# A change to a kernel

A Trainium2 kernel in raw Bass. Each change is traced through the code before it is run; then its result is given, and at the end why.

## The inputs

From the reference program:

~~~python
kernel_name = 'mk_adj_preln_d4_adj_r2_0abb9e'
~~~

The reference program's inputs, by name, type and shape:

~~~text
x: float32 [2048, 128]
adj: float32 [2048, 2048]
L0_gnn_W: float32 [128, 128]
L0_gnn_b: float32 [128]
L1_gnn_W1: float32 [64, 128]
L1_gnn_W2: float32 [64, 64]
L1_gnn_W3: float32 [64, 128]
L1_gnn_U1: float32 [2, 128, 128]
L1_gnn_U2: float32 [2, 128, 128]
L1_gnn_ln_g: float32 [128]
L1_gnn_ln_b: float32 [128]
L2_gnn_W: float32 [128, 128]
L3_gnn_weight: float32 [128, 128]
L3_gnn_bias: float32 [128]
~~~

## The kernel

This version passes the check below. Parts that the changes do not touch are left out, as marked.

~~~python
from contextlib import ExitStack, contextmanager
import numpy as np
import concourse.bass as bass
from concourse import mybir
ALU = mybir.AluOpType
ACT = mybir.ActivationFunctionType
AX = mybir.AxisListType
F32 = mybir.dt.float32
I32 = mybir.dt.int32
U8 = mybir.dt.uint8
P = 128
N = 2048
NT = N // P
DA = 64
BK = 512
G = BK // P
NB = NT // G
STEPS = 2
TOP_P = 0.9
LN_EPS = 1e-5
CLIP0 = 0.02
Z90 = 1.2816
D90 = 0.1755
BEND = 8.0
REACH = 1.2
REACH_HI = 1.95
SOFT = (40.0, 20.0)
AHEAD = 7.0
ROUNDING = 2e-5
LEAN = 0.2
UNIT = 2 * P
UNITS = N // UNIT
UNITS_IN = (4, 2, 2, 0, 4, 2, 2, 0)
COLUMNS = tuple(range(8)) + (0, 1, 3, 4, 5, 6, 7, 2)
HALF = NT // 2
ABOVE = 1.0001
TOP = 8
TIE = 8
UNSURE = 4
WINDOW = 32
SETS = 8
MAXNORM = float(np.float32(1.0 - 1e-5))
CLIP = float(np.float32(1.0 - 1e-7))
ATANH_MAXNORM = 0.5 * float(np.log((1.0 + MAXNORM) / (1.0 - MAXNORM)))
TINY = 1e-15
W1T, W3T, W2T, U1T, U2T, L2WT, L3WT = 0, 1, 2, 3, 5, 7, 8
B0, LNG, LNB, B3 = 0, 1, 2, 3
class Steps:
    def __init__(self, eng, sem):
        self.eng, self.sem, self.base, self.n = eng, sem, 0, 0
    def put(self, ins):
        ins.then_inc(self.sem, 1)
        self.n += 1
    def wait(self, back=0):
        self.eng.wait_ge(self.sem, self.base + self.n - back)
    def __call__(self, ins):
        self.put(ins)
        self.wait()
    def settle(self):
        self.eng.sem_inc(self.sem, 1)
        self.n += 1
    @contextmanager
    def loop(self, i, trips, each):
        at = self.base + self.n
        self.base, self.n = at + i * each, 0
        yield
        assert self.n == each, (self.n, each)
        self.base, self.n = at + trips * each, 0
def over(ap, shape):
    return ap.unsqueeze(2).to_broadcast(shape)
def gnn_kernel(nc, x, adj, W0, b0, W1, W2, W3, U1, U2, ln_g, ln_b, L2W, L3W, b3, out):
    x_rows = x.rearrange("(t p) c -> p t c", p=P)
    out_rows = out.rearrange("(t p) c -> p t c", p=P)
    adj_tiles = adj.rearrange("(t p) j -> p t j", p=P)
    keep_x1 = nc.dram_tensor("keep_x1", [N, P], F32).ap().rearrange("(t p) c -> p t c", p=P)
    keep_z = nc.dram_tensor("keep_z", [N, P], F32).ap().rearrange("(t p) c -> p t c", p=P)
    keep_at = nc.dram_tensor("keep_at", [UNITS * P, NT * UNIT], F32).ap()\
        .rearrange("(u p) (j c) -> p u j c", p=P, c=UNIT)
    deg_dram = nc.dram_tensor("keep_degrees", [NT, P], F32).ap()
    with ExitStack() as ctx:
        def sb(name, shape, dt=F32):
            return ctx.enter_context(nc.sbuf_tensor(name, shape, dt))
        def sem(name):
            return ctx.enter_context(nc.semaphore(name))
        AT = sb("AT", [P, UNITS, NT, UNIT])
        row = AT[:, :, :, :].rearrange("p u j c -> p (u j c)").rearrange("p (r n) -> p r n", n=N)
        EA = sb("EA", [P, G, N])
        EB = row[:, 0:G, :]
        K = sb("K", [P, NT, P])
        hr = sb("hr", [P, NT, P])
        R = sb("R", [P, NT, P])
        XT = sb("XT", [P, N])
        XR = XT[:, :].rearrange("p (t c) -> p t c", c=P)
        keys = K[0:DA, :, :].rearrange("p t c -> p (t c)")
        ST = [sb(f"ST{i}", [P, BK]) for i in range(2)]
        T = sb("T", [P, G, P])
        WT = sb("WT", [P, 9, P])
        BC = sb("BC", [P, 4, P])
        ident = sb("ident", [P, P])
        W0s = XT[:, 0:P]
        cands = [row[:, 12 + k, :] for k in range(G)]
        tied = row[:, 10, :]
        act_junk = [row[:, 8, 3 * BK:4 * BK].bitcast(U8), BC[:, :, :].rearrange("p m c -> p (m c)").bitcast(U8)]
        slab = AT[:, 2, :, :]
        Xf = row[:, 11, :].rearrange("p (t c) -> p t c", c=P)
        unit_st = [row[:, 8, 2 * BK + q * UNIT:2 * BK + (q + 1) * UNIT] for q in range(2)]
        tops = [row[:, 9, (m + 1) * BK:(m + 1) * BK + SETS * G * TOP].rearrange("p (k e) -> p k e", k=G)
                for m in range(2)]
        lists = row[:, 9, 3 * BK:4 * BK]
        L, LS = [lists[:, m * G * WINDOW:(m + 1) * G * WINDOW].rearrange("p (k e) -> p k e", k=G) for m in range(2)]
        CUT, MK = [row[:, 9, m * BK + BK // 2:m * BK + BK // 2 + G * (WINDOW - 1)].rearrange("p (k e) -> p k e", k=G)
                   for m in (1, 2)]
        V, CU = [lists[:, BK // 2 + m * G * TOP:BK // 2 + (m + 1) * G * TOP].rearrange("p (k e) -> p k e", k=G)
                 for m in range(2)]
        junks = [row[:, 10, k * BK:(k + 1) * BK].bitcast(U8) for k in range(G)]
        xa_rows = row[:, 6, :].rearrange("p (t c) -> p t c", c=P)
        xaT = row[:, 7, :]
        stg = [row[:, 8, i * BK:(i + 1) * BK] for i in range(2)]
        xa2T = row[:, 9, 0:BK]
        M = EA[:, 2, :].rearrange("p (t c) -> p t c", c=P)
        z1r = EA[:, 3, :].rearrange("p (t c) -> p t c", c=P)
        xs = EA[:, 1, 0:BK]
        hs = EA[:, 1, BK:2 * BK]
        U = EA[:, 0, :].rearrange("p (t c) -> p t c", c=P)
        rs = sb("rs", [P, NT])
# ... lines 126 to 136 left out
        Z = sb("Z", [P, 2, G])
# ... lines 138 to 142 left out
        soft, num, den, pa, pb, ahead, seen8, after, f_old = [se[:, m, :] for m in range(9)]
# ... lines 144 to 154 left out
        dn = sb("dn", [P, G], I32)
        uf = sb("uf", [P, G])
        ne = sb("ne", [P, G])
        bi = sb("bi", [P, 1], I32)
        s4 = sb("s4", [P, 6, G])
        clip = sb("clip", [P, 3])
        fl = sb("fl", [P, 32], I32)
        ft = sb("ft", [P, 32], I32)
        ones = sb("ones", [P, WINDOW])
        Sk = sb("Sk", [P, G])
        rS = sb("rS", [P, 2, G])
        h3_rows = [T, U[:, 3 * G:4 * G, :]]
        kept_pos = [U[:, G * (q + 1):G * (q + 2), :] for q in range(2)]
        hy = EA[:, 1, 2 * BK:2 * BK + 12 * NT].rearrange("p (m t) -> p m t", t=NT)
        sqj = EA[:, 3, 0:BK].rearrange("p (k c) -> p k c", c=P)
        hm = EA[:, 1, 2 * BK + 12 * NT:2 * BK + 13 * NT].bitcast(I32)
        PS = ctx.enter_context(nc.psum_tensor("PS", [P, 8, BK], F32))
        def bank(b):
            return PS[:, b, :]
        def halves(b):
            return PS[:, b, :].rearrange("p (a c) -> p a c", c=UNIT)
        def rows(b):
            return PS[:, b, :].rearrange("p (k c) -> p k c", c=P)
        names = """in_x in_small ident_ok expo_ok wt_t wt_ok nat_sum at_t at_out pw_in pw_out h_ready h_t h_st
            s_mm s_out nd_ok deg_t deg_s deg_d1 deg_d2 y_ok ps_mm ps_st ps_t ps_u ps_row ps_z z_dma
            sums x1_dma late_in dve_steps act_steps pool_steps k_mm k_out t1_mm t1_out q_mm q_out
            logits_ok negmax_ok exp_ok round_steps kept_ok e_turned e_copied ex_mm ex_ok
            ex_turned exT_ok z_mm z_ok m_mm h2_ok m_st m_t xc_ok xc_t xc_st xc_mm h3_ok h3_t h3_st
            mx_mm mx_sb af_in af_out out_ok bc_dma root_ok z_summed h3_sq mx_sq
            sure_steps ksum_ok mean_mm mean_ok lnz_ok gap_ok guess_steps guess_ok
            cs_ok at_saved un_half un_st un_t un_row un_pr un_z th_ok sum_ok roots_ok fin_sq bias_ok h2_t h2_st hw_mm x2_ok"""
        (in_x, in_small, ident_ok, expo_ok, wt_t, wt_ok, nat_sum, at_t, at_out, pw_in, pw_out,
         h_ready, h_t, h_st, s_mm, s_out, nd_ok, deg_t, deg_s, deg_d1, deg_d2, y_ok, ps_mm, ps_st,
         ps_t, ps_u, ps_row, ps_z, z_dma, sums, x1_dma, late_in, dve_steps, act_steps, pool_steps,
         k_mm, k_out, t1_mm, t1_out, q_mm, q_out, logits_ok, negmax_ok, exp_ok, round_steps,
         kept_ok, e_turned, e_copied, ex_mm, ex_ok, ex_turned, exT_ok, z_mm, z_ok,
         m_mm, h2_ok, m_st, m_t, xc_ok, xc_t, xc_st, xc_mm, h3_ok, h3_t, h3_st, mx_mm, mx_sb, af_in,
         af_out, out_ok, bc_dma, root_ok, z_summed, h3_sq, mx_sq, sure_steps,
         ksum_ok, mean_mm, mean_ok, lnz_ok, gap_ok, guess_steps, guess_ok,
         cs_ok, at_saved, un_half, un_st, un_t, un_row, un_pr, un_z, th_ok, sum_ok, roots_ok, fin_sq, bias_ok, h2_t, h2_st, hw_mm, x2_ok) = [sem(n) for n in names.split()]
        slab_in = [sem(f"slab_in{i}") for i in range(2)]
        nat_in = [sem(f"nat_in{i}") for i in range(G)]
        nat_eb = [sem(f"nat_eb{i}") for i in range(G)]
        at_back = [sem(f"at_back{i}") for i in range(NB)]
        out_done = [sem(f"out_done{i}") for i in range(2)]
        one_from = {"pe": (s_mm, h_t, ps_t, xc_mm, mx_mm, h3_t),
                    "act": (h_st, s_out, ps_st, mx_sb), "dve": (ps_row,)}
        def start_at_one(eng, name):
            for s in one_from[name]:
                eng.sem_inc(s, 1)
        BOTH = (0, NB)
        MEANS = P
        LN_ROOTS = 5 * NB + 3
        ORDER = (1, 2, 3, 0)
        def natural(t):
            s = t % (2 * G)
            return EA[:, s, :] if s < G else EB[:, s - G, :]
        def natural_in(t):
            s = t % (2 * G)
            return (nat_in[s], 16 * (NB + 1 + t // (2 * G))) if s < G else (nat_eb[s - G], 16 * (1 + t // (2 * G)))
        def half(gi, k):
            return 4 * (k % 2) if gi in BOTH else 0
        def sums_by(gi, m=0):
            return 2 * ((2 * G - 1) * (gi - gi // NB - 1) + G * m)
        block = ctx.enter_context(nc.Block())
        raw = hr
        small = [(W0s, W0), (BC[:, B0, :], b0.unsqueeze(0).to_broadcast([P, P])), (raw[0:DA, 0, :], W1),
                 (raw[0:DA, 1, :], W3), (raw[0:DA, 2, 0:DA], W2), (raw[:, 3, :], U1[0]), (raw[:, 4, :], U1[1]),
                 (raw[:, 5, :], U2[0]), (raw[:, 6, :], U2[1]), (raw[:, 7, :], L2W), (raw[:, 8, :], L3W)]
        def blk_tiles(i):
            return bass.ds(i * G, G)
        @block.sync
        def _(sp):
# ... lines 228 to 236 left out
            sp.wait_ge(deg_s, 1)
            sp.dma_start(deg_dram, ST[1][0:NT, 0:P]).then_inc(deg_d1, 16)
            sp.wait_ge(deg_d1, 16)
            sp.wait_ge(at_t, 4 * NT)
# ... lines 241 to 243 left out
            with sp.Fori(0, UNITS) as u:
                sp.dma_start(keep_at[:, bass.ds(u, 1), :, :], AT[:, bass.ds(u, 1), :, :]).then_inc(at_saved, 16)
            with sp.Fori(0, NB) as i:
                sp.wait_ge(h_ready, NB + i + 1)
                sp.dma_start(keep_x1[:, blk_tiles(i), :], K[:, blk_tiles(i), :]).then_inc(x1_dma, 16)
            sp.wait_ge(at_saved, 16 * UNITS)
            sp.wait_ge(cs_ok, 1)
            sp.wait_ge(ps_mm, NB)
            for u in range(2 * UNITS + 1):
                if u < 2 * UNITS:
                    c = COLUMNS[u]
                    for h in range(2):
                        if u > 0:
                            sp.wait_ge(un_half, 2 * u + h - 1)
                        sp.dma_start(slab[:, h * HALF:(h + 1) * HALF, :], keep_at[:, c, h * HALF:(h + 1) * HALF, :])\
                          .then_inc(slab_in[h], 16)
                if 0 < u <= UNITS:
                    c = u - 1
                    q = c % 2
                    sp.wait_ge(un_z, u)
                    sp.dma_start(keep_z[:, 2 * c:2 * c + 2, :], T[:, 2 * q:2 * q + 2, :]).then_inc(z_dma, 16)
            sp.wait_ge(z_dma, UNITS * 16)
            def back(u):
                sp.dma_start(AT[:, u, :, :], keep_at[:, u, :, :]).then_inc(at_back[u // 2], 16)
            def natural_load(t):
                sp.dma_start(natural(t), adj_tiles[:, t, :]).then_inc(natural_in(t)[0], 16)
            sp.wait_ge(exp_ok, 2 * NT)
            sp.wait_ge(x1_dma, 16 * NB)
            sp.dma_start(K[:, :, :], keep_x1).then_inc(late_in, 16)
            sp.wait_ge(kept_ok, 2 * NB - 1)
            sp.dma_start(z1r, keep_z).then_inc(late_in, 16)
            for t in range(G):
                if t == G - 1:
                    sp.wait_ge(z_summed, 1)
                natural_load(t)
            sp.wait_ge(sum_ok, sums_by(2 * NB - 1, 1) + 2 * (G - 1))
            for n, src in ((1, ln_g), (2, ln_b), (3, b3)):
                sp.dma_start(BC[:, n, :], src.unsqueeze(0).to_broadcast([P, P])).then_inc(bc_dma, 16)
# ... lines 282 to 296 left out
            sp.wait_ge(m_mm, NT)
            back(0)
            back(1)
            for b in range(NB):
                sp.wait_ge(out_ok, b + 1)
                sp.dma_start(out_rows[:, b * G:(b + 1) * G, :], kept_pos[b % 2]).then_inc(out_done[b % 2], 16)
            for q in range(2):
                sp.wait_ge(out_done[q], 16 * NB // 2)
        @block.gpsimd
        def _(pool):
            pool.memset(ident[:, :], 0.0).then_inc(pool_steps, 1)
            pool.wait_ge(pool_steps, 1)
            pool.affine_select(out=ident[:, :], in_=ident[:, :], compare_op=ALU.not_equal, fill=1.0, base=0,
                               pattern=[[-1, P]], channel_multiplier=1).then_inc(ident_ok, 1)
            pool.memset(ex[:, 0, :], -0.5).then_inc(expo_ok, 1)
            pool.memset(ex[:, 1, :], 0.5).then_inc(expo_ok, 1)
            pool.wait_ge(ident_ok, 1)
            pool.wait_ge(expo_ok, 2)
            def power(dst, src, e, n, count):
                pool.wait_ge(pw_in, count)
                pool.tensor_tensor(dst, src, ex[:, e, 0:n], ALU.pow).then_inc(pw_out, 1)
            with pool.Fori(0, NB) as i:
                power(sm[:, 3, :], sm[:, 2, :], 0, G, i + 1)
            n = NB
            power(Dn[:, :], rs[:, :], 0, NT, n + 1)
            power(ndr[:, :], nd[:, :], 0, NT, n + 2)
            n += 2
            with pool.Fori(0, NB) as i:
                power(sm[:, 3, :], sm[:, 2, :], 0, G, n + 1 + i)
            n += NB
            power(esc[:, :], cs[:, :], 1, NT, n + 1)
            n += 1
            for gi in range(STEPS * NB):
                pool.wait_ge(exp_ok, G * gi + G)
                if gi > 1:
                    pool.wait_ge(kept_ok, gi - 1)
                pool.tensor_tensor(sZ[:, gi % 2, :], Z[:, gi % 2, :], ex[:, 1, 0:G], ALU.pow).then_inc(root_ok, 1)
                if gi == 2 * NB - 1:
                    pool.wait_ge(late_in, 2 * 16)
                    pool.wait_ge(un_z, 2 * UNITS)
                    pool.tensor_tensor(XR, XR, z1r, ALU.add).then_inc(z_summed, 1)
                    pool.wait_ge(z_summed, 1)
                    pool.tensor_tensor(XR, XR, hr[:, :, :], ALU.add).then_inc(z_summed, 1)
            with pool.Fori(0, NB) as i:
                for q in range(2):
                    power(sm[:, 3 + 2 * q, :], sm[:, 2 + 2 * q, :], 0, G, n + 1 + q + 2 * i)
            n += 2 * NB
            with pool.Fori(0, NB) as i:
                power(sm[:, 3, :], sm[:, 2, :], 0, G, n + 1 + i)
            n += NB
            pool.wait_ge(bias_ok, 1)
            pool.tensor_tensor(hy[:, 5, :], hy[:, 2, :], ex[:, 1, 0:NT], ALU.pow).then_inc(roots_ok, 1)
            for c0, c1, done in ((G, NT, NT - G), (0, G, NT)):
                pool.wait_ge(h3_sq, done)
                pool.wait_ge(mx_sq, done)
                pool.tensor_tensor(hy[:, 3:5, c0:c1], hy[:, 0:2, c0:c1],
                                   ex[:, 1, 0:2 * (c1 - c0)].rearrange("p (a b) -> p a b", a=2), ALU.pow)\
                    .then_inc(roots_ok, 1)
            power(hy[:, 3, :], hy[:, 0, :], 1, NT, n + 1)
            n += 1
            for b in range(NB):
                pool.wait_ge(fin_sq, G * (b + 1))
                power(sm[:, 2:4, :].rearrange("p a b -> p (a b)"), sm[:, 0:2, :].rearrange("p a b -> p (a b)"),
                      1, 2 * G, n + 1 + b)
        @block.tensor
        def _(pe):
            def turn(dst, src):
                p = src.shape[0]
                return pe.transpose(dst, src, ident[0:p, 0:p])
            start_at_one(pe, "pe")
            pe.wait_ge(ident_ok, 1)
            with pe.Fori(0, NB) as i:
                for s in range(G):
# ... lines 370 to 383 left out
                    if s == 3:
# ... lines 385 to 387 left out
                        for k in range(4):
                            mm = pe.matmul(bank(1)[:, k * P:(k + 1) * P], ST[0][:, k * P:(k + 1) * P], W0s,
                                           start=True, stop=True)
                        mm.then_inc(s_mm, 1)
            pe.wait_ge(at_out, 4 * NT + 4)
            turn(bank(4)[:, 0:DA], raw[0:DA, 0, :])
# ... lines 394 to 401 left out
            def passes(p, left, unit_diagonal):
                def rows_out(b, q):
                    pe.wait_ge(ps_st, 1 + NB * p + b + 1)
                    pe.wait_ge(ps_row, 1 + NB * p + b)
                    for k in range(4):
                        tr = turn(bank(6)[:, k * P:(k + 1) * P], ST[q][:, k * P:(k + 1) * P])
                    tr.then_inc(ps_t, 1)
                for i in range(NB // 2):
                    for q in range(2):
                        b = 2 * i + q
                        pe.wait_ge(ps_st, 1 + NB * p + 2 * i)
                        for j in range(NT):
# ... lines 414 to 420 left out
                            if q == 1 and j == 3:
                                rows_out(2 * i, 0)
                        mm.then_inc(ps_mm, 1)
                    rows_out(2 * i + 1, 1)
            def unit_sums(u):
                p, c = u // UNITS, COLUMNS[u]
                if u == UNITS:
                    pe.wait_ge(un_row, UNITS)
                if u > 0:
                    pe.wait_ge(un_st, u)
                    pe.wait_ge(un_row, min(u, UNITS))
                left = hr if p == 0 else Xf
                for j in range(NT):
# ... lines 434 to 437 left out
                    if j == HALF - 1:
                        mm.then_inc(un_half, 1)
                    if j == 0:
                        for k in range(2):
                            pe.matmul(bank(6)[:, (2 + k) * P:(3 + k) * P], left[:, 2 * c + k, :], ident[:, :],
                                      start=False, stop=False)
                mm.then_inc(un_half, 1)
            def unit_rows(u):
                p, c = u // UNITS, COLUMNS[u]
                st = unit_st[u % 2]
                pe.wait_ge(un_st, u + 1)
                if p == 0:
                    for k in range(2):
                        tr = turn(bank(6)[:, (2 + k) * P:(3 + k) * P], st[:, k * P:(k + 1) * P])
                    tr.then_inc(un_t, 1)
                if u > 0:
                    pe.wait_ge(un_z, u)
                for k in range(2):
                    mm = pe.matmul(bank(7)[:, (2 + k) * P:(3 + k) * P], st[:, k * P:(k + 1) * P], WT[:, U1T + p, :],
                                   start=True, stop=True)
                mm.then_inc(un_pr, 1)
            pe.wait_ge(wt_ok, 6)
            pe.wait_ge(y_ok, 1)
# ... lines 461 to 470 left out
            def units_by(gi):
                return sum(UNITS_IN[:gi])
            def queries(step, g):
# ... lines 474 to 482 left out
                if g == 2:
                    issued += min(G, UNITS_IN[NB * step])
                if issued > 0:
                    pe.wait_ge(un_z, issued)
                pe.matmul(bank(7)[0:DA, :], WT[:, W1T, 0:DA], src[:, g * BK:(g + 1) * BK], start=True, stop=True)\
                  .then_inc(t1_mm, 1)
                pe.wait_ge(t1_out, gi + 1)
                pe.matmul(bank(7)[0:DA, :], WT[0:DA, W2T, 0:DA], ST[0][0:DA, :], start=True, stop=True)\
                  .then_inc(q_mm, 1)
            def means(step, g):
                gi = NB * step + g
                pe.wait_ge(q_out, gi + 1)
                pe.wait_ge(ksum_ok, step + 1)
                if gi > 0:
                    pe.wait_ge(mean_ok, gi)
                for k in range(G):
                    mm = pe.matmul(bank(6)[:, MEANS + G * (gi % 2) + k:MEANS + G * (gi % 2) + k + 1],
                                   ST[1][0:DA, k * P:(k + 1) * P], ksum[0:DA, :], start=True, stop=True)
                mm.then_inc(mean_mm, 1)
            def logits(step, g, k):
                gi = NB * step + g
                pe.wait_ge(q_out, gi + 1)
                if gi in BOTH:
                    used = G * gi + k - 1 if k > 1 else G * gi
                else:
                    used = G * gi + k
                if used > 0:
                    pe.wait_ge(exp_ok, used)
                if gi in BOTH and k == 1:
                    pe.wait_ge(mean_ok, gi + 1)
                for n in range(4):
                    mm = pe.matmul(bank(half(gi, k) + n), ST[1][0:DA, k * P:(k + 1) * P],
                                   keys[:, n * BK:(n + 1) * BK],
                                   start=True, stop=True)
                mm.then_inc(logits_ok, 1)
            def unit(step, g, u, early=False):
                pe.wait_ge(mean_ok, NB * step + (2 if early else min(g + 3, NB)))
                if step + g > 0:
                    pe.wait_ge(z_ok, G * (NB * step + g))
                unit_sums(u)
                unit_rows(u)
            def result_turned(step, g, k):
                gi = NB * step + g
                c = G * gi + k
                pe.wait_ge(ex_ok, c + 1)
                if c > 0:
                    pe.wait_ge(z_ok, c)
                pe.wait_ge(q_out, min(gi + 3, NB * (step + 1)))
                src = xa_rows[:, G * g + k, :] if step == 0 else T[:, k, :]
                turn(bank(7)[:, 0:P], src).then_inc(ex_turned, 1)
            def projected(step, g, k):
                pe.wait_ge(exT_ok, G * (NB * step + g) + k + 1)
                aT = xaT[:, (G * g + k) * P:(G * g + k + 1) * P] if step == 0 else xa2T[:, k * P:(k + 1) * P]
                mm = pe.matmul(bank(7)[:, P:2 * P], aT, WT[:, U2T + step, :], start=True, stop=(step == 0))
                if step == 1:
                    mm = pe.matmul(bank(7)[:, P:2 * P], ident[:, :], R[:, G * g + k, :], start=False, stop=True)
                mm.then_inc(z_mm, 1)
            def attend(step, g, k, between=None):
                gi = NB * step + g
                left = hr if step == 0 else xa_rows
                if k == 0:
                    pe.wait_ge(kept_ok, gi + 1)
                    pe.wait_ge(mean_ok, min(gi + 3, NB * (step + 1)))
                    pe.wait_ge(un_st, units_by(gi + 1))
                    pe.wait_ge(un_z, units_by(gi + 1))
                c = G * gi + k
                def turns(b):
                    u = 4 * c + b
                    if u > 1:
                        pe.wait_ge(e_copied, u - 1)
                    elif u == 0:
                        pe.wait_ge(ps_st, 1 + NB)
                    for n in range(4):
                        j = 4 * b + n
                        tr = turn(bank(4 + b % 2)[:, n * P:(n + 1) * P], cands[k][:, j * P:(j + 1) * P])
                    tr.then_inc(e_turned, 1)
                def mults(b):
                    u = 4 * c + b
                    pe.wait_ge(e_copied, u + 1)
                    if b == 0 and c > 0:
                        pe.wait_ge(ex_ok, c)
                    for n in range(4):
                        j = 4 * b + n
                        mm = pe.matmul(bank(6)[:, 0:P], stg[b % 2][:, n * P:(n + 1) * P], left[:, j, :],
                                       start=(j == 0), stop=(j == NT - 1))
                    mm.then_inc(ex_mm, 1)
                turns(0)
                turns(1)
# ... lines 571 to 625 left out
            def multiplied(t):
                here, count = natural_in(t)
                pe.wait_ge(here, count)
                pe.wait_ge(h2_ok, t // G + 1)
                for n in range(4):
                    mm = pe.matmul(bank(n), hr[:, t, :], natural(t)[:, n * BK:(n + 1) * BK],
                                   start=(t == 0), stop=(t == NT - 1))
                mm.then_inc(m_mm, 1)
            def two_products(t):
                multiplied(t)
                multiplied(t + 1)
# ... lines 637 to 639 left out
            for b in range(NB):
# ... lines 641 to 645 left out
                for k in range(4):
                    tr = turn(bank(4 + b)[:, k * P:(k + 1) * P], hr[:, b * G + k, :])
                tr.then_inc(h2_t, 1)
            for n in range(NB):
                pe.wait_ge(m_st, n + 1)
                pe.wait_ge(h2_st, n + 1)
                for k in range(4):
                    mm = pe.matmul(bank(4 + n)[:, k * P:(k + 1) * P], ST[n % 2][:, k * P:(k + 1) * P],
                                   WT[:, L2WT, :], start=True, stop=True)
                mm.then_inc(m_t, 1)
            def own_part(b):
                for k in range(4):
                    mm = pe.matmul(bank(b)[:, k * P:(k + 1) * P], XT[:, (b * G + k) * P:(b * G + k + 1) * P],
                                   WT[:, L2WT, :], start=True, stop=True)
                mm.then_inc(hw_mm, 1)
            def combined(i, part):
                q = i % 2
                if part == 0:
                    pe.wait_ge(ps_st, 1 + NB + i + 1)
                    pe.wait_ge(ps_row, 1 + NB + i)
                    for k in range(4):
                        tr = turn(bank(6)[:, k * P:(k + 1) * P], ST[q][:, k * P:(k + 1) * P])
                    tr.then_inc(ps_t, 1)
                elif part == 1:
                    pe.wait_ge(h3_ok, i + 1)
                    pe.wait_ge(x2_ok, NB)
                    for k in range(4):
                        tr = turn(bank(1)[:, k * P:(k + 1) * P], h3_rows[q][:, k, :])
                    tr.then_inc(h3_t, 1)
                else:
                    pe.wait_ge(h3_st, 1 + i)
                    pe.wait_ge(mx_sb, 1 + i)
                    for k in range(4):
                        mm = pe.matmul(bank(2)[:, k * P:(k + 1) * P], hs[:, k * P:(k + 1) * P], WT[:, L3WT, :],
                                       start=True, stop=True)
                    mm.then_inc(mx_mm, 1)
            PARTS = {1: 0, 11: 1, 14: 2}
            for i in range(NB):
# ... lines 684 to 686 left out
                for j in range(NT):
# ... lines 688 to 693 left out
                    if i > 0 and j in PARTS:
                        combined(i - 1, PARTS[j])
                mm.then_inc(ps_mm, 1)
            for part in range(3):
                combined(NB - 1, part)
            def last_rows(b):
                q = b % 2
                pe.wait_ge(ps_st, 1 + 2 * NB + b + 1)
                if b > 1:
                    pe.wait_ge(ps_row, 1 + 2 * NB + b - 1)
                    pe.wait_ge(fin_sq, G * (b - 1))
                for k in range(4):
                    tr = turn(bank(6 + q)[:, k * P:(k + 1) * P], ST[q][:, k * P:(k + 1) * P])
                tr.then_inc(ps_t, 1)
            for b in range(NB):
                pe.wait_ge(ps_st, 1 + 2 * NB + b - 1)
                for j in range(NT):
# ... lines 711 to 714 left out
                    if b > 0 and j == 3:
                        last_rows(b - 1)
                mm.then_inc(ps_mm, 1)
            last_rows(NB - 1)
        @block.scalar
        def _(act):
            def settle():
                act.sem_inc(act_steps, 1)
            def copy(dst, src):
                return act.activation(dst, src, ACT.Copy)
# ... lines 725 to 729 left out
            with act.Fori(0, NB) as i:
                for s in range(G):
# ... lines 732 to 737 left out
                    if s == 2:
                        act.wait_ge(h_t, 1 + i + 1)
                        act.wait_ge(s_mm, 1 + i)
                        copy(ST[0][:, :], bank(0)).then_inc(h_st, 1)
                    if s == 3:
                        act.wait_ge(s_mm, 1 + i + 1)
                        settle()
                        copy(R[:, blk_tiles(i), :], rows(1)).then_inc(s_out, 1)
            act.wait_ge(wt_t, 1)
            copy(WT[:, 0, 0:DA], bank(4)[:, 0:DA]).then_inc(wt_ok, 1)
            copy(WT[:, 1, 0:DA], bank(4)[:, P:P + DA]).then_inc(wt_ok, 1)
            copy(WT[0:DA, 2, 0:DA], bank(4)[0:DA, 2 * P:2 * P + DA]).then_inc(wt_ok, 1)
            copy(WT[:, 3, :], bank(4)[:, 3 * P:4 * P]).then_inc(wt_ok, 1)
            copy(WT[:, 4:8, :], rows(5)).then_inc(wt_ok, 1)
            copy(WT[:, 8, :], bank(6)[:, 0:P]).then_inc(wt_ok, 1)
            act.wait_ge(deg_t, 1)
            copy(ST[1][0:NT, 0:P], bank(2)[0:NT, 0:P]).then_inc(deg_s, 1)
            def block_out(p, i, q, waits):
                b = 2 * i + q
                act.wait_ge(ps_mm, NB * p + b + 1)
                for s, v in waits:
                    act.wait_ge(s, 1 + v + 2 * i)
                copy(ST[q][:, :], bank(4 + q)).then_inc(ps_st, 1)
            act.wait_ge(deg_d1, 16)
            with act.Fori(0, NB // 2) as i:
# ... lines 763 to 772 left out
            for b in range(NB):
                act.wait_ge(h_t, 1 + NB + b + 1)
                copy(XT[:, b * BK:(b + 1) * BK], bank(b)).then_inc(h_st, 1)
            def queries(step, g):
                gi = NB * step + g
                act.wait_ge(t1_mm, gi + 1)
                copy(ST[0][0:DA, :], bank(7)[0:DA, :]).then_inc(t1_out, 1)
                act.wait_ge(q_mm, gi + 1)
                copy(ST[1][0:DA, :], bank(7)[0:DA, :]).then_inc(q_out, 1)
            def unit_sums(u):
                act.wait_ge(un_half, 2 * u + 2)
                if u > 1:
                    act.wait_ge(un_pr, u - 1)
                copy(unit_st[u % 2], bank(6)[:, 2 * P:4 * P]).then_inc(un_st, 1)
            def unit_rows(u):
                p, c = u // UNITS, COLUMNS[u]
                if p == 0:
                    act.wait_ge(un_t, u + 1)
                    for k in range(2):
                        j = 2 * c + k
                        o = act.activation(Xf[:, j, :], bank(6)[:, (2 + k) * P:(3 + k) * P], ACT.Copy,
                                           scale=ri[:, j:j + 1])
                    o.then_inc(un_row, 1)
                act.wait_ge(un_pr, u + 1)
                if p == 0 and u > 1:
                    act.wait_ge(z_dma, 16 * (u - 1))
                for k in range(2):
                    j = 2 * c + k
                    o = act.activation(T[:, 2 * (u % 2) + k, :] if p == 0 else XR[:, j, :], bank(7)[:, (2 + k) * P:(3 + k) * P], ACT.Copy,
                                       scale=ri[:, j:j + 1])
                o.then_inc(un_z, 1)
            def unit(u):
                unit_sums(u)
                unit_rows(u)
            def exponential(step, g, k):
                gi = NB * step + g
                E = EA if g % 2 == 0 else EB
# ... lines 810 to 812 left out
                if k == 0 and gi == 1:
                    act.wait_ge(at_saved, 16 * UNITS)
                act.wait_ge(negmax_ok, G * gi + k + 1)
                b = half(gi, k)
# ... lines 817 to 822 left out
            def guess(step, g):
                gi = NB * step + g
                act.wait_ge(gap_ok, gi + 1)
                act.activation(width, gap, ACT.Ln, scale=2.0).then_inc(guess_steps, 1)
                act.wait_ge(guess_steps, 2 * gi + 1)
                act.activation(width, width, ACT.Exp, scale=0.5).then_inc(guess_steps, 1)
                act.activation(e_top, top_ln, ACT.Exp)
                act.wait_ge(guess_steps, 2 * gi + 2)
                act.activation(e_width, width, ACT.Exp, scale=-Z90).then_inc(guess_ok, 1)
            def sums_below(step, g, m, tiles):
                gi = NB * step + g
                E = EA if g % 2 == 0 else EB
                th = guesses[g % 2][:, 0, :]
                n = sums_by(gi, m)
                act.wait_ge(th_ok, 2 * (gi - gi // NB - 1) + m + 1)
                n += 2 * tiles[0]
                for k in tiles:
# ... lines 840 to 847 left out
                def result_out(k):
                    c = G * gi + k
                    act.wait_ge(ex_turned, c + 1)
                    dst = xaT[:, (G * g + k) * P:(G * g + k + 1) * P] if step == 0 else xa2T[:, k * P:(k + 1) * P]
                    copy(dst, bank(7)[:, 0:P]).then_inc(exT_ok, 1)
                    act.wait_ge(z_mm, c + 1)
                    copy(R[:, G * g + k, :], bank(7)[:, P:2 * P]).then_inc(z_ok, 1)
# ... lines 855 to 888 left out
                    def unit_next():
                        nonlocal u
                        if u < last:
                            unit(u)
                            u += 1
# ... lines 894 to 950 left out
            def function(dst, src, f, n, **k):
                act.wait_ge(af_in, n)
                act.activation(dst, src, f, **k).then_inc(af_out, 1)
            def logs(n):
                function(hy[:, 8, :], hy[:, 7, :], ACT.Ln, n, bias=1.0)
                function(hy[:, 9, :], hy[:, 7, :], ACT.Ln, n, scale=-1.0, bias=1.0)
# ... lines 957 to 973 left out
        def _(dve):
            v = Steps(dve, dve_steps)
            GP = [P, G, P]
            def tt(o, x0, x1, op):
                return dve.tensor_tensor(o, x0, x1, op)
            def ts(o, x0, s1, op1, s2=None, op2=None):
                return dve.tensor_scalar(o, x0, s1, s2, op1, op2) if op2 is not None else \
                    dve.tensor_scalar(o, x0, s1, None, op1)
            def stt(o, x0, s, op0, x1, op1, **k):
                return dve.scalar_tensor_tensor(out=o, in0=x0, scalar=s, in1=x1, op0=op0, op1=op1, **k)
            def total(o, x0, op=ALU.add):
                return dve.tensor_reduce(o, x0, AX.X, op)
            def centred(dst, src):
                v.settle()
                v(total(sm[:, 0, :], src))
                v(ts(sm[:, 1, :], sm[:, 0, :], 1.0 / P, ALU.mult))
                v(tt(dst, src, over(sm[:, 1, :], GP), ALU.subtract))
            def variance(c, sq, q=0):
                v(tt(sq, c, c, ALU.mult))
                v(total(sm[:, 0, :], sq))
                ts(sm[:, 2 + 2 * q, :], sm[:, 0, :], 1.0 / P, ALU.mult, LN_EPS, ALU.add).then_inc(pw_in, 1)
            def scaled(c, count, q=0):
                dve.wait_ge(pw_out, count)
                v(tt(c, c, over(sm[:, 3 + 2 * q, :], GP), ALU.mult))
            def normed(src, sq, count):
                centred(T[:, :, :], src)
                variance(T[:, :, :], sq)
                scaled(T[:, :, :], count)
# ... lines 1002 to 1037 left out
            def edges(j):
                col = AT[:, :, bass.ds(j, 1), :].rearrange("p u j c -> p u (j c)")
                v(stt(junk0, col, 1.0, ALU.mult, degrees, ALU.mult, accum_out=es[:, bass.ds(j, 1)]))
            EARLY = 4
# ... lines 1042 to 1073 left out
            def twice(ap):
                return ap.unsqueeze(1).to_broadcast([P, 2, G])
            def s_(m):
                return s4[:, m, :]
            class Guess:
                def __init__(self, rows_):
                    self.th, self.th_neg, self.fval, self.step_u, self.inv_slope, self.rZ, self.Tt, self.margin, \
                        self.spare = [rows_[:, m, :] for m in range(9)]
            guess_of = [Guess(rows_) for rows_ in guesses]
            def row_max(gi, k, odd=0):
                par, b = gi % 2, half(gi, odd)
                dve.wait_ge(logits_ok, G * gi + k + 1)
                v(dve.tensor_reduce(mxv[:, odd:odd + 1], PS[:, b:b + 4, :], AX.XY, ALU.max))
                ts(negmax[:, par, bass.ds(k, 1)], mxv[:, odd:odd + 1], -1.0, ALU.mult).then_inc(negmax_ok, 1)
            def row_maxima(gi):
                with dve.Fori(0, G // 2) as i, v.loop(i, G // 2, 2):
                    for q in range(2):
                        row_max(gi, 2 * i + q, q)
            def logit_mean(gi):
                par = gi % 2
                dve.wait_ge(mean_mm, gi + 1)
                ts(mean, PS[:, 6, MEANS + G * par:MEANS + G * par + G], 1.0 / N, ALU.mult).then_inc(mean_ok, 1)
            def guess_gap(gi):
                par = gi % 2
                dve.wait_ge(mean_ok, gi + 1)
                dve.wait_ge(negmax_ok, G * gi + G)
                v(tt(mean, mean, negmax[:, par, :], ALU.add))
                dve.wait_ge(lnz_ok, gi + 1)
                v(tt(gap, lnz, mean, ALU.subtract))
                v(ts(gap, gap, 1e-6, ALU.max, 30.0, ALU.min))
                tt(top_ln, gap, lnz, ALU.add).then_inc(gap_ok, 1)
# ... lines 1105 to 1138 left out
                def __init__(self, sm_, reg, each):
                    self.sem, self.reg, self.each = sm_, reg, each
                    self.at, self.n = dve.snap(reg), 0
                def put(self, ins):
                    ins.then_inc(self.sem, 1)
                    self.n += 1
                def wait(self, back=0):
                    dve.wait_ge(self.sem, self.at + (self.n - back))
                def __call__(self, ins):
                    self.put(ins)
                    self.wait()
                def settle(self):
                    dve.sem_inc(self.sem, 1)
                    self.n += 1
                def end(self):
                    assert self.n == self.each, (self.n, self.each)
                    dve.reg_add(self.reg, self.reg, self.each)
            def any_row(w):
                w(dve.transpose(ft[:, :], fl[:, :]))
                w(dve.tensor_reduce(fl[:, 1:2], ft[:, :], AX.X, ALU.max))
            def load_more(c=0):
                for m in range(4):
                    dve.reg_load(more[m], fl[32 * m + c:32 * m + c + 1, 1:2])
                for m in range(1, 4):
                    dve.reg_add(more[0], more[0], more[m])
            def unfinished(w, window):
                w.put(tt(s_(3), t_, lo, ALU.is_gt))
                w.put(tt(s_(5), t_, hi, ALU.is_lt))
                w.put(stt(s_(2), lo, float(window), ALU.mult, f_hi, ALU.add))
                w(ts(clip[:, 2:3], clip[:, 0:1], 0.5, ALU.is_lt))
                w(tt(s_(3), s_(3), s_(5), ALU.mult))
                w(ts(s_(3), s_(3), clip[:, 2:3], ALU.max))
                w(stt(s_(2), s_(2), 0.0, ALU.is_lt, s_(3), ALU.mult))
                w(dve.tensor_reduce(fl[:, 0:1], s_(2), AX.X, ALU.max))
                any_row(w)
# ... lines 1174 to 1214 left out
            def mass_above(E, gi, k):
                v.put(stt(junks[k], E[:, k, :], guess_of[gi % 2].th[:, k:k + 1], ALU.is_ge, E[:, k, :],
                          ALU.mult, accum_out=Fv[:, k:k + 1]))
            def surplus(q):
                v(tt(q.fval, Fv[:, :], q.Tt, ALU.subtract))
            def surplus_below(q, gi, m):
                dve.wait_ge(sum_ok, sums_by(gi, m) + 2 * (G - m))
                v.put(stt(pa, below[:, 1, :], float(N), ALU.add, q.th, ALU.mult))
                v(tt(pb, below[:, 0, :], q.spare, ALU.add))
                v(stt(q.fval, pa, -0.5, ALU.mult, pb, ALU.add))
            def bounded(q):
                v(tt(is_neg[:, :], q.fval, q.margin, ALU.is_lt))
                v.put(dve.copy_predicated(q.th_neg, is_neg[:, :], q.th))
            def stepped(q, reach, least=-REACH):
                v(ts(q.step_u, q.step_u, reach, ALU.min, least, ALU.max))
                v.put(ts(pa, q.step_u, 2.0, ALU.add))
                v(ts(pb, q.step_u, -1.0, ALU.mult, 2.0, ALU.add))
                v.put(tt(pa, pa, q.th, ALU.mult))
                v(dve.reciprocal(pb, pb))
                v(tt(q.th, pa, pb, ALU.mult))
                v(tt(q.th, q.th, q.th_neg, ALU.min))
            def first_step(q):
                v.put(tt(pa, q.fval, q.rZ, ALU.mult))
                bounded(q)
                v.put(tt(q.step_u, q.fval, q.inv_slope, ALU.mult))
                v(ts(pa, pa, 1.0, ALU.add))
                v(dve.reciprocal(pa, pa))
                v(tt(q.step_u, q.step_u, pa, ALU.mult))
                stepped(q, REACH)
            def remember(q, m):
                v.put(ts(soft, q.th, SOFT[m], ALU.mult))
                v.put(stt(num, q.step_u, -1.0, ALU.mult, q.step_u, ALU.max))
                v.put(dve.tensor_copy(f_old, q.fval))
                if m == 1:
                    v.put(ts(ahead, q.th, AHEAD, ALU.mult))
            def weigh(q):
                v.put(tt(pa, soft, q.inv_slope, ALU.mult))
            def weighed():
                v.put(tt(num, num, pa, ALU.add))
# ... lines 1254 to 1303 left out
            def under(w, E, bound, k, **kw):
                w.put(stt(cands[k], E[:, k, :], bound[:, k:k + 1], ALU.is_lt, E[:, k, :], ALU.mult, **kw))
            def scanned(w, L, LS, n, first):
                for k in range(G):
                    w.put(dve.tensor_tensor_scan(LS[:, k, :], ones[:, 0:n], L[:, k, :], first[:, k:k + 1],
                                                 ALU.mult, ALU.add))
                w.wait()
            def crossing(w, L, LS, n):
                scanned(w, L, LS, n, f_hi)
                w(ts(LS[:, :, 0:n - 1], LS[:, :, 0:n - 1], 0.0, ALU.is_ge, 4.0, ALU.mult))
                w(tt(L[:, :, 1:n], L[:, :, 1:n], LS[:, :, 0:n - 1], ALU.add))
                w(total(s_(0), L[:, :, :], ALU.min))
            def crossing_checked(q):
                n = WINDOW
                scanned(v, L, LS, n, q.fval)
                v.put(ts(s_(3), LS[:, :, n - 2], 0.0, ALU.is_lt))
                v(ts(MK[:, :, :], LS[:, :, 0:n - 1], 0.0, ALU.is_ge))
                v(tt(CUT[:, :, :], L[:, :, 1:n], MK[:, :, :], ALU.mult))
                v(stt(L[:, :, 1:n], MK[:, :, :], 4.0, ALU.mult, L[:, :, 1:n], ALU.add))
                v.put(total(s_(0), L[:, :, :], ALU.min))
                v.put(total(after, CUT[:, :, :], ALU.max))
                v.put(ts(s_(4), q.fval, 0.0, ALU.is_ge))
            def masked(w, E):
                for k in range(G):
                    w.put(stt(cands[k], E[:, k, :], s4[:, 0, k:k + 1], ALU.is_ge, E[:, k, :], ALU.mult,
                              accum_out=Sk[:, k:k + 1]))
            def ties(w):
                for k in range(G):
                    w(stt(tied, cands[k], s4[:, 0, k:k + 1], ALU.is_equal, cands[k], ALU.mult,
                          accum_out=Fv[:, k:k + 1]))
                w(ts(s_(3), s_(0), 1.5, ALU.mult))
                w(tt(fl[:, TIE:TIE + G], Fv[:, :], s_(3), ALU.is_gt))
# ... lines 1336 to 1367 left out
            def doubtful():
                v.wait()
                v(tt(s_(3), s_(3), s_(4), ALU.max))
                v.put(tt(fl[:, TIE:TIE + G], after, s_(0), ALU.is_ge))
                v.put(tt(s_(5), seen8, s_(0), ALU.is_ge))
                v(tt(s_(4), after, s_(0), ALU.is_ge))
                v(tt(s_(3), s_(5), s_(3), ALU.max))
                v.put(dve.tensor_reduce(fl[:, UNSURE:UNSURE + 1], s_(3), AX.X, ALU.max))
                v(tt(s_(4), s_(4), s_(3), ALU.max))
                v(dve.tensor_reduce(fl[:, 0:1], s_(4), AX.X, ALU.max))
                any_row(v)
# ... lines 1379 to 1381 left out
                def next_max(k):
                    if left > 0:
                        row_max(gi + 1, k, k % 2)
                if gi in BOTH:
                    def early():
                        logit_mean(gi + 1)
                        next_max(0)
# ... lines 1389 to 1468 left out
            def tiles(b):
                return slice(b * G, (b + 1) * G)
            def mean_of():
                v.wait()
                v(ts(sm[:, 1, :], sm[:, 0, :], 1.0 / P, ALU.mult))
            def squared(x0, scratch, q):
                for k in range(G):
                    v.put(stt(scratch[:, k, :], x0[:, k, :], 1.0, ALU.mult, x0[:, k, :], ALU.mult,
                              accum_out=sm[:, 0, k:k + 1]))
                v.wait()
                v(ts(sm[:, 2 + 2 * q, :], sm[:, 0, :], 1.0 / P, ALU.mult, LN_EPS, ALU.add))
                dve.sem_inc(pw_in, 1)
            def norm_a(b):
                dve.wait_ge(z_ok, NT + G * (b + 1))
                for t in range(b * G, (b + 1) * G):
                    v.put(stt(R[:, t, :], R[:, t, :], 1.0, ALU.mult, XR[:, t, :], ALU.add,
                              accum_out=sm[:, 0, t % G:t % G + 1]))
                mean_of()
            def norm_b(b):
                Rb = R[:, tiles(b), :]
                v(tt(Rb, Rb, over(sm[:, 1, :], GP), ALU.subtract))
                squared(Rb, sq[0], 0)
                v(tt(K[:, tiles(b), :], K[:, tiles(b), :], BC[:, LNB, :].unsqueeze(1).to_broadcast(GP), ALU.add))
            def norm_c(b):
                dve.wait_ge(pw_out, n + 1 + 2 * b)
                for t in range(b * G, (b + 1) * G):
                    v.put(stt(R[:, t, :], R[:, t, :], sm[:, 3, t % G:t % G + 1], ALU.mult, BC[:, LNG, :], ALU.mult))
                v.wait()
                for t in range(b * G, (b + 1) * G):
                    v.put(stt(K[:, t, :], K[:, t, :], 1.0, ALU.mult, R[:, t, :], ALU.add,
                              accum_out=sm[:, 0, t % G:t % G + 1]))
                mean_of()
                v(tt(hr[:, tiles(b), :], K[:, tiles(b), :], over(sm[:, 1, :], GP), ALU.subtract))
                squared(hr[:, tiles(b), :], sq[1], 1)
            def norm_d(b):
                dve.wait_ge(pw_out, n + 2 + 2 * b)
                for t in range(b * G, (b + 1) * G):
                    v.put(ts(hr[:, t, :], hr[:, t, :], sm[:, 5, t % G:t % G + 1], ALU.mult, 0.0, ALU.max))
                v.wait()
                dve.sem_inc(h2_ok, 1)
# ... lines 1509 to 1533 left out
            def with_bias(b):
                v(tt(Ub, M[:, tiles(b), :], BC[:, B3, :].unsqueeze(1).to_broadcast(GP), ALU.mult))
                v(total(mb[:, tiles(b)], Ub))
# ... lines 1537 to 1560 left out
            ALL = [P, NT, P]
            def h_(m, k=None):
                return hy[:, m, :] if k is None else hy[:, m:k, :]
# ... lines 1564 to 1576 left out
            def inverses():
                for m in range(3):
                    v.put(dve.reciprocal(h_(m), h_(3 + m)))
                dve.wait_ge(mx_sb, 1 + NB)
                with_bias(ORDER[NB - 1])
# ... lines 1582 to 1665 left out
_INS = ['x', 'adj', 'L0_gnn_W', 'L0_gnn_b', 'L1_gnn_W1', 'L1_gnn_W2', 'L1_gnn_W3', 'L1_gnn_U1', 'L1_gnn_U2',
        'L1_gnn_ln_g', 'L1_gnn_ln_b', 'L2_gnn_W', 'L3_gnn_weight', 'L3_gnn_bias']
def kernel(**inputs):
# ... lines 1669 to 1674 left out
    for name in _INS:
        a = _np.ascontiguousarray(inputs[name])
        arrays[f"in_{name}"] = a
        args.append(nc.dram_tensor(f"in_{name}", a.shape, _mybir.dt.from_np(a.dtype), kind="ExternalInput").ap())
    args.append(nc.dram_tensor("out", (N, P), F32, kind="ExternalOutput").ap())
# ... lines 1680 to 1683 left out
~~~

## The check

Each version is built for the chip and then run in the instruction-level simulator with its race detector on. The run must end, and the outputs must be finite and agree with the reference within bounds. A version can fail by a data race, a semaphore race, a deadlock, NaN or inf, wrong values, a read of memory that it has not written, or a refusal by the build. The simulator fills memory that was never written with NaN and refuses most reads of bytes that still belong to an earlier tile.

## Change 1, to the kernel above

~~~diff
--- before.py
+++ after.py
@@ -92,6 +92,7 @@
         XT = sb("XT", [P, N])
         XR = XT[:, :].rearrange("p (t c) -> p t c", c=P)
         keys = K[0:DA, :, :].rearrange("p t c -> p (t c)")
+        wide_keys = K[:, :, :].rearrange("p t c -> p (t c)")
         ST = [sb(f"ST{i}", [P, BK]) for i in range(2)]
         T = sb("T", [P, G, P])
         WT = sb("WT", [P, 9, P])
@@ -182,7 +183,7 @@
             ex_turned exT_ok z_mm z_ok m_mm h2_ok m_st m_t xc_ok xc_t xc_st xc_mm h3_ok h3_t h3_st
             mx_mm mx_sb af_in af_out out_ok bc_dma root_ok z_summed h3_sq mx_sq
             sure_steps ksum_ok mean_mm mean_ok lnz_ok gap_ok guess_steps guess_ok
-            cs_ok at_saved un_half un_st un_t un_row un_pr un_z th_ok sum_ok roots_ok fin_sq bias_ok h2_t h2_st hw_mm x2_ok"""
+            cs_ok at_saved un_half un_st un_t un_row un_pr un_z th_ok sum_ok roots_ok fin_sq bias_ok h2_t h2_st hw_mm x2_ok zero_ok"""
         (in_x, in_small, ident_ok, expo_ok, wt_t, wt_ok, nat_sum, at_t, at_out, pw_in, pw_out,
          h_ready, h_t, h_st, s_mm, s_out, nd_ok, deg_t, deg_s, deg_d1, deg_d2, y_ok, ps_mm, ps_st,
          ps_t, ps_u, ps_row, ps_z, z_dma, sums, x1_dma, late_in, dve_steps, act_steps, pool_steps,
@@ -191,7 +192,7 @@
          m_mm, h2_ok, m_st, m_t, xc_ok, xc_t, xc_st, xc_mm, h3_ok, h3_t, h3_st, mx_mm, mx_sb, af_in,
          af_out, out_ok, bc_dma, root_ok, z_summed, h3_sq, mx_sq, sure_steps,
          ksum_ok, mean_mm, mean_ok, lnz_ok, gap_ok, guess_steps, guess_ok,
-         cs_ok, at_saved, un_half, un_st, un_t, un_row, un_pr, un_z, th_ok, sum_ok, roots_ok, fin_sq, bias_ok, h2_t, h2_st, hw_mm, x2_ok) = [sem(n) for n in names.split()]
+         cs_ok, at_saved, un_half, un_st, un_t, un_row, un_pr, un_z, th_ok, sum_ok, roots_ok, fin_sq, bias_ok, h2_t, h2_st, hw_mm, x2_ok, zero_ok) = [sem(n) for n in names.split()]
         slab_in = [sem(f"slab_in{i}") for i in range(2)]
         nat_in = [sem(f"nat_in{i}") for i in range(G)]
         nat_eb = [sem(f"nat_eb{i}") for i in range(G)]
@@ -324,6 +325,13 @@
             with pool.Fori(0, NB) as i:
                 power(sm[:, 3, :], sm[:, 2, :], 0, G, n + 1 + i)
             n += NB
+            pool.wait_ge(pw_out, n)
+            pool.wait_ge(ps_t, 1 + NB)
+            pool.memset(ST[1][DA:P, :], 0.0).then_inc(zero_ok, 1)
+            pool.wait_ge(zero_ok, 1)
+            pool.wait_ge(x1_dma, 16 * NB)
+            pool.memset(wide_keys[DA:P, :], 0.0).then_inc(zero_ok, 1)
+            pool.wait_ge(zero_ok, 2)
             power(esc[:, :], cs[:, :], 1, NT, n + 1)
             n += 1
             for gi in range(STEPS * NB):
@@ -510,9 +518,11 @@
                     pe.wait_ge(exp_ok, used)
                 if gi in BOTH and k == 1:
                     pe.wait_ge(mean_ok, gi + 1)
+                if gi == 0 and k == 0:
+                    pe.wait_ge(zero_ok, 2)
                 for n in range(4):
-                    mm = pe.matmul(bank(half(gi, k) + n), ST[1][0:DA, k * P:(k + 1) * P],
-                                   keys[:, n * BK:(n + 1) * BK],
+                    mm = pe.matmul(bank(half(gi, k) + n), ST[1][:, k * P:(k + 1) * P],
+                                   wide_keys[:, n * BK:(n + 1) * BK],
                                    start=True, stop=True)
                 mm.then_inc(logits_ok, 1)
             def unit(step, g, u, early=False):
~~~

### Trace

1. The diff by hunk.
   - `wide_keys` is a new view of all 128 partitions of `K`, beside `keys = K[0:DA]`. It takes no space.
   - `names` and the unpacked tuple each gain `zero_ok` at the end, one semaphore more.
   - Pool, after the second LN `Fori`, gets waits on `pw_out`, `ps_t` and `x1_dma`, memsets of `ST[1][DA:P, :]` and `wide_keys[DA:P, :]`, and two waits on its own `zero_ok`.
   - PE `logits` gets a wait `zero_ok >= 2` at gi 0, k 0. Its operands widen from 64 to 128 partitions; banks `half(gi, k) + n` stay.

2. Names and counts. Both lists grow by one name in the same last position, so the unpacking still matches. About 110 named semaphores plus 2 + 4 + 4 + 4 + 2 indexed ones stay below the 256 on the core, of which some are reserved. This closes.

3. Operand legality. `ST[1][:, k*P:(k+1)*P]` is [128, 128] and `wide_keys[:, n*BK:(n+1)*BK]` is [128, 512] fp32, giving a [128, 512] output of one 2 KiB bank. Both operands start at partition 0 with equal contraction length 128. The memsets write SBUF from Pool, partitions 64 to 127, unit step: [64, 512] and [64, 2048]. Neither touches PSUM. Legal.

4. Who supplies the upper half of the stationary operand? Queries write `copy(ST[1][0:DA, :], bank(7)[0:DA, :])`, partitions 0 to 63 only, for all eight gi. Pool writes partitions 64 to 127, all 512 columns. For k = 0, 1, 3 the columns 0:128, 128:256, 384:512 are inside. No NaN or old value remains there once the memset has landed.

5. Does the `ST[1]` memset meet an earlier user? `block_out` fills `ST[q]` whole with `then_inc(ps_st, 1)`; `rows_out(b, q)` reads it and increments `ps_t`. `ps_t` starts at 1 through `start_at_one`. Pass 0 runs i = 0, 1 and q = 0, 1, giving rows_out for b = 0, 1, 2, 3 and values 2, 3, 4, 5. `pool.wait_ge(ps_t, 1 + NB)` waits for 5, the last turn, which reads `ST[1]`. The Trainium skill's TensorE page says matmuls complete in program order, so earlier turns are done too. The full write for b = 3 precedes that turn by `ps_st`. The earlier degree DMA out of `ST[1][0:NT, 0:P]` is ordered by `act.wait_ge(deg_d1, 16)` ahead of the block copies.

6. Can another `ps_t` increment meet that wait early? The next producers are `combined` and `last_rows`, which wait `ps_st` at 1 + NB + i + 1 and beyond, after attention. Only pass 0 can make the value 5.

7. Does a later writer refill `ST[1]`'s upper half before the last logits? Between pass 0 and step 1 the printed writers are the `[0:DA]` copies; unit sums use `unit_st` in row 8 of `AT`, and attention uses `stg`, also in row 8. Full writes return with DVE's `sq` scratch in `norm_b` and `norm_c`, after `exp_ok` has reached 32, and with the m_st and later ps_st stages, which follow the attention on PE and ACT. The zeros survive through gi = 7.

8. Who supplies `K[64:128]` for the moving operand? The Pool memset covers 16 tiles by 128 = 2048 columns. n = 0 reads 0:512, n = 3 reads 1536:2048. The lower half is still the `keys` data. The products in the upper 64 rows are 0 * 0, so logits are unchanged.

9. Does the memset erase residual rows still needed? `sp.dma_start(keep_x1[...], K[...]).then_inc(x1_dma, 16)` runs for i = 0 to 3 after `h_ready >= NB + i + 1`, total 64. Pool waits `16 * NB` = 64, the full total, so even with DMAs finishing out of order all four have landed and read their source. Each was preceded by DVE's write of its `K` block, so that write is ordered too.

10. Is another engine still reading x1 from `K` then, for instance the turns into `XT`? The PE lines that increment `h_t` for those are left out. The printed scheme keeps the residual in `K` and the normalised, rectified rows in `hr`: `norm_c` writes `hr` as `K` less its mean, `norm_d` rectifies `hr`, and `turn(..., hr[:, b * G + k, :])` makes the transposed rows. `left = hr` in unit sums and attention agrees. The separate saving of `K` fits it as well. A turn out of `K` is not shown; if an unseen one existed, `x1_dma` would not order it. This remains a small residue, not a finding.

11. Do the key copies collide with the memset? `keys` covers partitions 0 to 63 of `K`, the memset 64 to 127, so bytes are disjoint in either order. The key-sum is consumed as `ksum[0:DA, :]`.

12. Does the reload of `K` collide with the wide reads? `sp.wait_ge(exp_ok, 2 * NT)` precedes `sp.dma_start(K[:, :, :], keep_x1)`; 32 exponentials imply all 32 logits groups were finished. The memset is ordered before through `zero_ok`, PE and `logits_ok`. `norm_b` therefore sees all 128 partitions of x1 restored.

13. Does every logits call come after the zeros? The wait stands at gi = 0, k = 0, and PE runs its queue in order, so k = 1 (bank 4 up) and all later groups follow it. The PE page allows weight loads to be pulled ahead of matmuls in flight, but the wait is at the sequencer before them. Nothing reads the wide views earlier.

14. `zero_ok` itself. First memset gives 1, Pool waits 1, second gives 2, Pool waits 2. Both increments are ordered, and PE's wait for 2 needs both. The Pool page's warning on the eight cores does not bite: the two memsets write different tensors and the count is taken on completion.

15. Can the Pool waits stall forever? `pw_out >= n` with n = 2*NB + 2 = 10 counts Pool's own powers already issued: 4 + 2 + 4. `ps_t = 5` needs ACT, DVE and PE in pass 0, which come before any logits. `x1_dma` needs `h_ready` up to 8, produced from the LN powers already served, and the SP issues these DMAs before it waits on `at_saved`, `cs_ok` or `ps_mm`. The `esc` power is only delayed; a DVE wait for it would have to stand before `h_ready` 8 to make a cycle, and the numbering puts that power after all four LN powers. PE's new wait depends on none of its own later work.

16. Weighing. No printed line gives a fault. The riskiest access is the memset of `wide_keys[DA:P, :]` over x1, closed by `pool.wait_ge(x1_dma, 16 * NB)` and by the later reload after `exp_ok` 32. The remaining doubt is an unseen reader of `K` after `h_ready`. The forecast is a pass.

Verdict before the run: it passes the check (chance of passing: 83 in 100).

### Result

The version passed the check. It also gave the right result on a Trainium2 chip.

## Why change 1 passed

A near version failed with a data race:

~~~text
RaceCondition: Serialization hazard (Pool instruction with Q7 core 4 writing SBUF partitions 64-79 then Pool instruction with Q7 core 0 writing SBUF partitions 64-79): the earlier instruction is Pool instruction #23 and engine Pool is only synchronized with Pool instructions through #22 when the current instruction issues; two Q7 cores both reading, or both writing, the same 16 SBUF partitions at the same time can corrupt data and hang the Pool engine (seen on trn2 hardware). Make the Pool engine wait for the earlier instruction's completion before it issues the current one.
Earlier instruction:
[cut]
~~~

From that version to this one:

~~~diff
--- before.py
+++ after.py
@@ -326,8 +326,11 @@
                 power(sm[:, 3, :], sm[:, 2, :], 0, G, n + 1 + i)
             n += NB
+            pool.wait_ge(pw_out, n)
             pool.wait_ge(ps_t, 1 + NB)
             pool.memset(ST[1][DA:P, :], 0.0).then_inc(zero_ok, 1)
+            pool.wait_ge(zero_ok, 1)
             pool.wait_ge(x1_dma, 16 * NB)
             pool.memset(wide_keys[DA:P, :], 0.0).then_inc(zero_ok, 1)
+            pool.wait_ge(zero_ok, 2)
             power(esc[:, :], cs[:, :], 1, NT, n + 1)
             n += 1
~~~

The easiest break is on Pool itself. Q7 cores are counted from an operand's start partition (a settled fact). The 128-partition `power` starts at 0, so its core 4 writes 64-79. `pool.memset(ST[1][DA:P, :], 0.0)` starts at 64, so its core 0 writes 64-79. The tensors differ, but the message states the rule by partitions: two cores must not both write the same 16 at once.

The near version lacks `pool.wait_ge(pw_out, n)`. Its message has core 4 first and core 0 second, with Pool synchronized only through the instruction before the earlier one. Up to this point only the two new memsets start at 64, and the last Pool instruction before them is the last LN `power`, so the pair is that `power`, then the first memset. With n = 4 + 2 + 4 = 10, the added wait requires every earlier power to be complete.

The mirrored pair is a memset on core 0, then `power(esc[:, :], ...)` on core 4. `pool.wait_ge(zero_ok, 2)` orders it. The near version stopped before showing that pair, so its failure is not run. The two memsets share start 64 and therefore the same cores.

For the data, `pool.wait_ge(x1_dma, 16 * NB)` keeps x1 until all four saves are done, and `pe.wait_ge(zero_ok, 2)` keeps the wide matmuls behind both memsets.

The trace in hindsight. The forecast was right, but the trace did not reach the closest risk. No step compared the start-0 powers with the start-64 memsets.

Step 14 is false: "does not bite: the two memsets write different tensors". The hazard goes by partitions and cores, whatever the tensor. It does bite between power and memset on both sides, where `pw_out >= 10` and `zero_ok >= 2` close it. The memset pair is safe because both start at 64.

Step 15 counted 10 correctly but tested that wait only for stalling. Step 2's "About 110 named semaphores" is 101 with `zero_ok`; its conclusion stands.

Steps 5 and 10 leaned on left-out lines, and step 10 guessed that the turns read `hr`. The pass settles its doubt about an unordered reader of `K` for the simulator, and the chip result was right.

To carry over. When a Pool instruction starting at partition 64 is put among Pool instructions starting at 0, check for a completion wait on both sides wherever different Q7 cores write the same 16 partitions, even when the tensors differ.
